# A change to a kernel

A Trainium2 kernel in raw Bass. Each change is traced through the code before it is run; then its result is given, and at the end why.

## The inputs

From the reference program:

~~~python
kernel_name = 'mk_flamingo_gated_d2_seqx_r4_1c288c'
~~~

The reference program's inputs, by name, type and shape:

~~~text
x: float32 [2, 512, 256]
ctx_768: float32 [2, 1024, 192]
mask_BxS2_bk0: bool [2, 1024]
g_xattn: float32 [2]
g_ffn: float32 [2]
L0_xattn_ln_x_g: float32 [192]
L0_xattn_ln_x_b: float32 [192]
L0_xattn_ln_l_g: float32 [256]
L0_xattn_ln_l_b: float32 [256]
L0_xattn_qn_g: float32 [64]
L0_xattn_kn_g: float32 [64]
L0_xattn_Wq: float32 [256, 256]
L0_xattn_Wkv: float32 [512, 192]
L0_xattn_Wlkv: float32 [512, 256]
L0_xattn_Wo: float32 [256, 256]
L0_xattn_bo: float32 [256]
L0_ffn_k0: bool [512, 1024]
L0_ffn_k1: bool [1024, 1024]
L0_ffn_k2: bool [1024, 256]
L0_ffn_s0: float32 []
L0_ffn_s1: float32 []
L0_ffn_s2: float32 []
L1_xattn_Wq: float32 [256, 1024]
L1_xattn_Wk: float32 [192, 1024]
L1_xattn_Wv: float32 [192, 1024]
L1_xattn_Wo: float32 [1024, 256]
L1_xattn_bo: float32 [256]
L1_ffn_gate_w: float32 [16, 256]
L1_ffn_gate_bias: float32 [16]
L1_ffn_w1: float32 [16, 192, 256]
L1_ffn_w2: float32 [16, 256, 192]
L1_ffn_w3: float32 [16, 192, 256]
L1_ffn_ws1: float32 [192, 256]
L1_ffn_ws2: float32 [256, 192]
L1_ffn_ws3: float32 [192, 256]
~~~

## The kernel

This version passes the check below. Parts that the changes do not touch are left out, as marked.

~~~python
from contextlib import ExitStack
import concourse.bass as bass
from concourse import mybir
from concourse.alu_op_type import AluOpType as ALU
F32 = mybir.dt.float32
F32R = mybir.dt.float32r
U8 = mybir.dt.uint8
U32 = mybir.dt.uint32
ACT = mybir.ActivationFunctionType
AX = mybir.AxisListType
P = 128
NB, S, D = 2, 512, 256
KT = D // P
TT = S // P
# ... lines 15 to 17 left out
DH = 64
NK0 = NCTX + S
NK1 = NCTX
HG = 4
# ... lines 22 to 24 left out
FF = 1024
MT = FF // P
E, EI = 16, 192
ET = 26
LN_EPS = 1e-5
SCALE = DH ** -0.5
# ... lines 31 to 36 stand in the diff
W1_COLS = 2048
WE_COLS = 768
CHUNK = 1024
R_LN, R_W, R_XC = 0, 4096, 10240
R_AT = 2048
# ... lines 42 to 44 left out
CONST = ["ln_x_g0", "ln_x_g1", "ln_x_b0", "ln_x_b1", "ln_l_g0", "ln_l_g1", "ln_l_b0", "ln_l_b1",
         "qn", "kn", "s0", "s1", "s2", "gx0", "gx1", "gf0", "gf1"]
# ... lines 47 to 52 left out
def program(nc, stack, x_d, ctx_d, ctxT_d, mask_d, cst_d, bo_d, gbias_d, w0_d, k0_d, k1_d, k2_d, w1_d,
            gw_d, we_d, eye_d, ones_d, iota_d, out_d, comb_d):
    def sb(name, shape, dt=F32):
        return stack.enter_context(nc.sbuf_tensor(name, shape, dt))
    def sem(name):
        return stack.enter_context(nc.semaphore(name))
    R = sb("R", [P, R_COLS], F32R)
# ... lines 60 to 62 left out
    cst = sb("cst", [P, 52])
    half_ones = sb("half_ones", [P, 2])
    tg = sb("tg", [P, 8])
    bo = sb("bo", [P, D])
# ... lines 67 to 72 left out
    FA = sb("FA", [P, 4096])
    FB = sb("FB", [P, 2816])
    wst = sb("wst", [P, 2048])
    LNH0 = R[:, R_LN:R_LN + 1024].rearrange("p (k n) -> p k n", k=KT)
    LNL0 = R[:, R_LN + 1024:R_LN + 2048].rearrange("p (k n) -> p k n", k=KT)
    LNH = R[:, R_LN:R_LN + 2048].rearrange("p (k n) -> p k n", k=KT)
    LNL = R[:, R_LN + 2048:R_LN + 4096].rearrange("p (k n) -> p k n", k=KT)
# ... lines 80 to 83 left out
    xn = FA[:, 1536:2560].rearrange("p (t n) -> p t n", t=TT)
    PS = stack.enter_context(nc.psum_tensor("PS", [P, 8, 512], F32))
    class Attention:
        def __init__(self, layer):
# ... lines 88 to 91 left out
            def take(cols):
                nonlocal at
                at += cols
                return R[:, at - cols:at]
# ... lines 96 to 113 left out
    L0, L1 = Attention(0), Attention(1)
    def key_block(i):
        return (i, slice(0, 512)) if i < 2 else ((i - 2) // 3, slice((i - 2) % 3 * 512, (i - 2) % 3 * 512 + 512))
# ... lines 117 to 119 left out
    h1 = [R[:, 18432 + 8192 * j:18432 + 8192 * (j + 1)].rearrange("p (k n) -> p k n", k=MT) for j in range(2)]
    fw0 = R[:, 34816:36864].rearrange("p (k n) -> p k n", k=KT)
    fw1 = R[:, 36864:38912].rearrange("p (r k n) -> p r k n", r=2, k=MT)
    fh2 = R[:, 38912:40960].rearrange("p (r j n) -> p r j n", r=2, j=2)
    fw2 = R[:, 9216:9728].rearrange("p (r n) -> p r n", r=2)
# ... lines 125 to 131 stand in the diff
    est = wst[:, 0:1536].rearrange("p (r n) -> p r n", r=2)
    silu = FA[:, 0:1024].rearrange("p (r n) -> p r n", r=2)
    hcomb = FA[:, 1024:2048].rearrange("p (r n) -> p r n", r=2)
    hful = FA[:, 2560:3584].rearrange("p (r n) -> p r n", r=2)
    comb = FB[:, 0:2048].rearrange("p (r n) -> p r n", r=2)
    gst = wst[:, 1536:1568]
    names = (
        "x_in0 x_in1 ctx_in mask_in cst_in bo_in w0_in0 w0_in1 w1_in k0_in k1_in0 k1_in1 ctxT_in0 ctxT_in1 gw_in we_in0 we_in1 comb_in0 comb_in1 "
        "comb_out stores zeroed gates bo_gated bo_added w0_split maskbias_ready "
        "ln_var ln_std ln_xn ln_turned ln_aff ln_hi ln_lo cx_var cx_std cx_xn cx_turned cx_aff cx_hi cx_lo "
        "qk0_done qk0_raw qk0_sq qk0_ss qk0_norm qk0_rr qk0_spread qk0_rb qk0_scaled qk0_hi qk0_lo v0_done v0_hi v0_lo "
        "scored maxed expd turned p_hi p_lo pv_done o_tmp o_sum rsum rspread rbc at_norm at_hi at_lo wo_done x_att "
        "q_twice cx_twice pj_done pj_hi pj_lo w1q_split w1o_split xc_hi xc_lo "
        "fw0_ready fw1_ready f1_done f2_done f_act f_hi f_lo f3_done x_ffn "
# ... lines 146 to 151 left out
    class Steps:
        def __init__(self, eng, name):
            self.eng, self.sem, self.base, self.n = eng, s[name], 0, 0
        def __call__(self, ins):
            self.n += 1
            ins.then_inc(self.sem, 1)
        def wait(self):
            self.eng.wait_ge(self.sem, self.base + self.n)
    mm = nc.tensor.matmul
    eye_ap = eye[:, :]
# ... lines 162 to 173 left out
    def wpair(layer, name, kt, width, a, b, rows=P):
# ... lines 175 to 182 left out
    halves = [(slice(0, DH), slice(DH, P)), (slice(DH, P), slice(0, DH))]
    block = stack.enter_context(nc.Block())
    @block.sync
    def _(sp):
        sp.sem_inc(s["f3_done"], AHEAD_F3)
# ... lines 188 to 190 left out
        sp.dma_start(cst[:, 0:NC_], cst_d).then_inc(s["cst_in"], 16)
        sp.dma_start(eye[:, :], eye_d).then_inc(s["cst_in"], 16)
        sp.dma_start(cst[:, 20:36], gbias_d.partition_broadcast(P)).then_inc(s["cst_in"], 16)
        sp.dma_start(cst[:, 36:52], iota_d.partition_broadcast(P)).then_inc(s["cst_in"], 16)
# ... lines 195 to 201 left out
        sp.dma_start(bo[:, :], bo_d[0:1, :].partition_broadcast(P)).then_inc(s["bo_in"], 16)
# ... lines 203 to 209 left out
        sp.wait_ge(s["bo_added"], NB)
        sp.dma_start(bo[:, :], bo_d[1:2, :].partition_broadcast(P)).then_inc(s["bo_in"], 16)
# ... lines 212 to 215 left out
        sp.dma_start(k0b, k0_d.rearrange("(k p) n -> p k n", p=P)).then_inc(s["k0_in"], 16)
# ... lines 217 to 230 left out
        for c in range(2):
            sp.wait_ge(s["xc_lo"], c + 1)
# ... lines 233 to 270 left out
    def _(pool):
        step = Steps(pool, "pool_step")
        g = nc.gpsimd
        def split(hi, lo, src):
            step(g.tensor_scalar(hi, src, 1.0, 0.0, ALU.mult, ALU.add))
            step.wait()
            return g.tensor_tensor(lo, src, hi.bitcast(F32), ALU.subtract)
        def stack_low(c, n):
            return g.tensor_scalar(WH[DC1:P, c:c + n], WL[DC1:P, c:c + n].bitcast(F32), 1.0, 0.0, ALU.mult, ALU.add)
        def copy_queries(L, C, count):
            name = "qk0_hi" if L.layer == 0 else "pj_hi"
            pool.wait_ge(s[name], count)
            for slot in range(HG):
                rows, other = halves[slot % 2]
                pool.sem_inc(s["pool_free"], 1)
                g.tensor_scalar(L.q[other, slot, :], L.q[rows, slot, :].bitcast(F32), 1.0, 0.0, ALU.mult,
                                ALU.add).then_inc(s["q_twice"], 1)
                pool.wait_ge(s["q_twice"], HG * C + slot + 1)
            pool.sem_inc(s["pool_free"], 1)
        g.memset(zero[:, :].bitcast(F32), 0.0).then_inc(s["zeroed"], 1)
        for c in range(W0_COLS // CHUNK):
            pool.wait_ge(s[f"w0_in{c % 2}"], 16 * (c // 2 + 1))
            src = wst[:, (c % 2) * CHUNK:(c % 2) * CHUNK + CHUNK]
            last = split(WH[:, c * CHUNK:(c + 1) * CHUNK], WL[:, c * CHUNK:(c + 1) * CHUNK], src)
            if c == W0["kv"] // CHUNK + 1:
                step(last)
                step.wait()
# ... lines 298 to 301 left out
        for b in range(NB):
            pool.wait_ge(s["ln_xn"], 2 * b + 1)
            pool.wait_ge(s["bo_gated"], 1)
            for t in range(TT):
                last = g.tensor_tensor(x[:, b * TT + t, :], x[:, b * TT + t, :], bo[:, :], ALU.add)
            last.then_inc(s["bo_added"], 1)
            pool.wait_ge(s["cx_hi"], 4 * b + 4)
            pool.wait_ge(s["bo_added"], b + 1)
            g.tensor_scalar(XC0[0][DC1:P, 1, :], XC0[0][0:DC1, 1, :].bitcast(F32), 1.0, 0.0, ALU.mult,
# ... lines 311 to 330 stand in the diff
                pool.wait_ge(s["f3_done"], AHEAD_F3 + 2 * m - 2)
            step(g.tensor_scalar(fw1[:, m % 2].rearrange("p k n -> p (k n)"), k12b[:, m % 2, 0:FF], 2.0, -1.0, ALU.mult, ALU.add))
            step.wait()
            g.tensor_scalar(fw2[:, m % 2], k12b[:, m % 2, FF:FF + D], 2.0, -1.0, ALU.mult, ALU.add).then_inc(s["fw1_ready"], 1)
            if m == 1:
                for c in range(4):
                    kt, h = c // 2, c % 2
                    pool.wait_ge(s[f"ctxT_in{h}"], 16 if kt == 0 else 48)
                    cols = slice(1024 * h, 1024 * h + 1024)
                    split(XC1[0][:, kt, cols], XC1[1][:, kt, cols], FB[:, cols]).then_inc(s["xc_lo"], 1)
# ... lines 341 to 343 left out
                step.wait()
# ... lines 345 to 348 left out
        for b in range(NB):
            pool.wait_ge(s["ln_xn"], 2 * NB + NB + b + 1)
            pool.wait_ge(s["bo_gated"], 2)
            for t in range(TT):
# ... lines 353 to 359 stand in the diff
            pool.wait_ge(s["pj_done"], 28 * i)
            n = W1["wo"]
            pool.sem_inc(s["pool_free"], 1)
            g.tensor_scalar(WH[:, 0:n], wst[:, 0:n], 1.0, 0.0, ALU.mult, ALU.add).then_inc(s["pool_step"], 1)
            pool.wait_ge(s["pool_step"], step.n + 3 * (i - 1) + 1)
            g.tensor_tensor(WL[:, 0:n], wst[:, 0:n], WH[:, 0:n].bitcast(F32), ALU.subtract).then_inc(s["pool_step"], 1)
# ... lines 366 to 370 left out
            copy_queries(L1, 2 * i + 2, 28 * i + 2)
            pool.wait_ge(s["wo_done"], 4 + 4 * i)
            pool.sem_inc(s["pool_free"], 1)
            g.tensor_scalar(WH[:, n:W1_COLS], wst[:, n:W1_COLS], 1.0, 0.0, ALU.mult, ALU.add).then_inc(s["pool_step"], 1)
            pool.wait_ge(s["pool_step"], step.n + 3 * (i - 1) + 3)
            g.tensor_tensor(WL[:, n:W1_COLS], wst[:, n:W1_COLS], WH[:, n:W1_COLS].bitcast(F32),
                            ALU.subtract).then_inc(s["w1o_split"], 1)
            pool.wait_ge(s["w1o_split"], i + 1)
        step.n += 3 * (NG1 - 1)
        copy_queries(L1, 2 * NG1 + 1, 28 * NG1 - 14 + 2)
# ... lines 381 to 384 left out
        with pool.Fori(0, ET // 2) as i:
            for r in range(2):
# ... lines 387 to 389 left out
                g.tensor_scalar(ew[r][0][:, 0:512], est[:, r, 0:512], 1.0, 0.0, ALU.mult, ALU.add).then_inc(s["pool_step"], 1)
                pool.wait_ge(s["pool_step"], base + 4 * i + 2 * r + 1)
                g.tensor_tensor(ew[r][1][:, 0:512], est[:, r, 0:512], ew[r][0][:, 0:512].bitcast(F32),
                                ALU.subtract).then_inc(s["e_split_in"], 1)
                pool.wait_ge(s["e_y"], AHEAD_Y + 4 * i + 2 * r - 2)
                pool.sem_inc(s["pool_free"], 1)
                g.tensor_scalar(ew[r][0][:, 512:768], est[:, r, 512:768], 1.0, 0.0, ALU.mult, ALU.add).then_inc(s["pool_step"], 1)
                pool.wait_ge(s["pool_step"], base + 4 * i + 2 * r + 2)
                g.tensor_tensor(ew[r][1][:, 512:768], est[:, r, 512:768], ew[r][0][:, 512:768].bitcast(F32),
# ... lines 399 to 409 stand in the diff
            G0 = L.ng * UNITS * C if L.layer == 0 else 32 * C + 32
            p, h, qt = u // 8, (u // 2) % 2, ((u // 4) % 2) * 2 + u % 2
            rows = slice(DH * h, DH * h + DH)
            if n == 0:
# ... lines 414 to 416 left out
            tok, keys = slice(qt * P, qt * P + P), slice(n * 512, n * 512 + 512)
# ... lines 418 to 422 left out
        def attention(L, b, C, filler=None):
            U0, K0 = UNITS * C, BLOCKS * C
            G0 = L.ng * UNITS * C if L.layer == 0 else 32 * C + 32
            def turn(u, g_):
# ... lines 427 to 432 left out
                for i in range(4):
                    c = (4 * g_ + i) * P
                    last = nc.tensor.transpose(out[:, i * P:i * P + P], L.probs[:, u % 2, c:c + P], eye_ap)
# ... lines 436 to 471 left out
        def out_rows(C):
            pe.wait_ge(s["rspread"], 2 * C + 2)
            for p in range(2):
                for qt in range(TT):
                    c = 512 * p + P * qt
                    last = mm(PS[:, 2 + 3 * p, qt * P:qt * P + P], FA[:, c:c + P], eye_ap, start=True, stop=True)
                last.then_inc(s["rbc"], 1)
        def out_project(L, C):
            pe.wait_ge(s["at_lo"], 2 * C + 2)
            for w in range(2):
                for e in range(2):
                    tt = 2 * w + e
                    pairs = [(tuple(L.at[j][:, p, tt * P:tt * P + P] for j in range(2)),
                              (WH[:, L.wo + p * D:L.wo + p * D + D], WL[:, L.wo + p * D:L.wo + p * D + D]))
                             for p in range(2)]
                    last = group(PS[:, 6 + w, e * D:e * D + D], three(pairs))
# ... lines 488 to 494 stand in the diff
                for kt in range(2):
                    rows = P if kt == 0 else DC1
                    for t in range(4):
                        last = nc.tensor.transpose(PS[0:rows, 2 + 2 * gg + kt, t * P:t * P + P],
                                                   ctx_v[:, 4 * gg + t, kt * P:kt * P + rows], eye_ap)
                    last.then_inc(s["cx_turned"], 1)
            pe.wait_ge(s["ln_lo"], 2 * b + 2)
# ... lines 502 to 511 left out
            lat = [(LNH0[:, kt, :], LNL0[:, kt, :]) for kt in range(KT)]
            for i in range(8):
                if i >= 4:
                    pe.wait_ge(s["qk0_sq"], 8 * b + i - 3)
                if i < 2:
                    passes = three([(wpair(0, "q", kt, 256, i * P, i * P + P), lat[kt]) for kt in range(KT)])
                else:
# ... lines 519 to 521 left out
                    else:
                        passes = three([(wpair(0, "lkv", kt, 512, p * P, p * P + P), lat[kt]) for kt in range(KT)])
# ... lines 524 to 527 left out
            for t in range(L0.kt):
# ... lines 529 to 532 left out
                else:
                    c = (t - CT) * P
                    passes = three([((LNH0[:, kt, c:c + P], LNL0[:, kt, c:c + P]), wpair(0, "lkv", kt, 512, 256, 512))
                                    for kt in range(KT)])
                group(PS[:, 5 + t % 3, 0:256], passes).then_inc(s["v0_done"], 1)
            for i in range(8):
# ... lines 539 to 541 left out
                for tt in range(TT):
                    c = 1792 + 512 * (i % 2) + tt * P
                    last = mm(PS[:, i % 4, tt * P:tt * P + P], FB[:, c:c + P], eye_ap, start=True, stop=True)
                last.then_inc(s["qk0_rb"], 1)
            pe.wait_ge(s["qk0_lo"], 8 * b + 8)
            pe.wait_ge(s["v0_lo"], 12 * b + 12)
            attention(L0, b, b)
            out_rows(b)
# ... lines 550 to 560 stand in the diff
                      for kt in range(KT) for X in (LNH, LNL)]
            group(PS[:, j % 4, :], passes).then_inc(s["f1_done"], 1)
        pe.wait_ge(s["zeroed"], 1)
        for w in range(4):
            last = mm(PS[:, 4 + w, :], zero[:, :], LNH[:, 0, 0:512], start=True, stop=False, skip_group_check=True)
        pe.wait_ge(s["f_lo"], 2 * MT)
        def ffn2(j, m, r, h):
            if h == 0:
                pe.wait_ge(s["fw1_ready"], m + 1)
            pe.wait_ge(s["f_act"], 2 * MT + j - 3)
            passes = [(fw1[:, r, kt, :], X[:, kt, h * 512:h * 512 + 512]) for kt in range(MT) for X in h1]
            group(PS[:, (2 * r + h) % 4, :], passes).then_inc(s["f2_done"], 1)
        def ffn3(j, r, h):
            pe.wait_ge(s["f_lo"], 2 * MT + j + 1)
# ... lines 575 to 579 left out
            last.then_inc(s["f3_done"], 1)
        ffn2(0, 0, 0, 0)
        with pe.Fori(0, MT // 2 - 1) as i:
            for c in range(4):
                ffn2(4 * i + c + 1, 2 * i + (c + 1) // 2, ((c + 1) // 2) % 2, (c + 1) % 2)
                ffn3(4 * i + c, c // 2, c % 2)
        base = 2 * MT - 4
        for c in range(4):
# ... lines 588 to 603 stand in the diff
                elif j < 6:
                    p, c = (j - 2) // 2, NCTX * b + (j - 2) % 2 * 512
                    passes = context_passes(1, "k", 256, p * P, p * P + P, XC1, c, c + 512, True)
                else:
                    c = NCTX * b + (j - 6) * P
                    passes = context_passes(1, "v", 256, 0, 256, XC1, c, c + P, False)
                    out = out[:, 0:256]
                group(out, passes).then_inc(s["pj_done"], 1)
        def heads(g_, more):
            for b in range(NB):
# ... lines 614 to 616 left out
                def next_projections(u):
# ... lines 618 to 622 left out
                    project(1 - b, J1, range(2) if u == UNITS - 1 else range(2, 4))
                attention(L1, b, C, next_projections if nxt else None)
                if nxt:
                    project(1 - b, J1, range(4, 6))
                out_rows(C)
                if nxt:
                    project(1 - b, J1, range(6, 8))
                    first_scores(C + 1, J1, 0)
                    pe.wait_ge(s["at_norm"], 2 * C + 2)
                    project(1 - b, J1, range(8, 14))
                if b == 0:
                    pe.wait_ge(s["w1o_split"], g_ + 1)
                out_project(L1, C)
                if nxt:
                    first_scores(C + 1, J1, 1)
        def first_scores(C, J1, u):
            if u == 0:
                pe.wait_ge(s["q_twice"], HG * C + HG)
            pe.wait_ge(s["pj_lo"], J1 + (14 if u else 6))
# ... lines 642 to 656 stand in the diff
            c = t * P
            passes = three([((LNH[:, kt, c:c + P], LNL[:, kt, c:c + P]), (gw[0][:, kt, :], gw[1][:, kt, :]))
                            for kt in range(KT)])
            last = group(PS[:, 2, t * E:t * E + E], passes)
        last.then_inc(s["gate_done"], 1)
        for w in range(4):
            last = mm(PS[:, 4 + w, :], zero[:, :], LNH[:, 0, 0:512], start=True, stop=False, skip_group_check=True)
        pe.wait_ge(s["rt_comb"], 1)
        for t in range(NB * TT):
            last = nc.tensor.transpose(PS[0:E, t // TT, (t % TT) * P:(t % TT) * P + P], wst[:, 1600 + t * E:1600 + t * E + E],
                                       eye_ap)
        last.then_inc(s["rt_turned"], 1)
        pe.wait_ge(s["rt_copied"], 2)
        def gate_up(j, tile, r, h):
# ... lines 671 to 673 left out
            for part in (1, 0):
                c = part * 256
                pairs = [((ew[r][0][:, c + kt * P:c + kt * P + P], ew[r][1][:, c + kt * P:c + kt * P + P]),
                          (LNH[:, kt, h * 512:h * 512 + 512], LNL[:, kt, h * 512:h * 512 + 512]))
                         for kt in range(KT)]
# ... lines 679 to 702 left out
    def _(act):
        a_ = nc.scalar.activation
        col = {n: cst[:, i:i + 1] for i, n in enumerate(CONST)}
        def ln_root(n, cols=TT):
            act.wait_ge(s["ln_var"], n)
            a_(rstd[:, 8:8 + cols], rstd[:, 0:cols], ACT.Sqrt).then_inc(s["ln_std"], 1)
# ... lines 709 to 715 stand in the diff
            if u == 0:
                first(act, "rsum", C)
                first(act, "rbc", 2 * C)
            act.wait_ge(s["maxed"], U0 + u + 1)
            first(act, "turned", G0 + L.ng * (u - 1))
            a_(L.probs[:, u % 2, :], L.score[u % 2], ACT.Exp, bias=nmax[:, u % 2:u % 2 + 1], scale=1.0,
               accum_out=sums[:, u:u + 1]).then_inc(s["expd"], 1)
        def attention(L, b, C, filler=None):
            U0, K0 = UNITS * C, BLOCKS * C
            G0 = L.ng * UNITS * C if L.layer == 0 else 32 * C + 32
            def out_copy(k):
# ... lines 727 to 729 left out
                a_(L.tmp[DH * h:DH * h + DH, k % 2, :], PS[0:DH, 7, 0:256], ACT.Copy).then_inc(s["o_tmp"], 1)
            if L.layer == 0:
                exp(L, C, 0)
            for u in range(UNITS + 3):
                if u >= 4 and u % 2 == 0:
                    out_copy(u // 2 - 2)
                if u < UNITS:
                    for g_ in range(L.ng):
# ... lines 738 to 741 left out
                        a_(L.pt[0][:, (u // 2) % 2, 4 * g_:4 * g_ + 4, (u % 2) * P:(u % 2) * P + P],
                           L.turn(u, g_).rearrange("p (t n) -> p t n", t=4), ACT.Copy).then_inc(s["p_hi"], 1)
# ... lines 744 to 747 left out
        def out_hi(L, C):
            for p in range(2):
                act.wait_ge(s["at_norm"], 2 * C + p + 1)
                a_(L.at[0][:, p, :], at32[:, p, :], ACT.Copy).then_inc(s["at_hi"], 1)
        act.wait_ge(s["cst_in"], 80)
        a_(tg[:, 0:4], cst[:, CONST.index("gx0"):CONST.index("gx0") + 4], ACT.Tanh).then_inc(s["gates"], 1)
        for b in range(NB):
            ln_root(2 * b + 1)
            act.wait_ge(s["cx_var"], b + 1)
            a_(rr[:, CT:2 * CT], rr[:, 0:CT], ACT.Sqrt).then_inc(s["cx_std"], 1)
            ln_root(2 * b + 2)
            act.wait_ge(s["ln_turned"], b + 1)
            for kt in range(KT):
                first(act, "qk0_lo", 8 * b)
                a_(FA[:, 2560 + 512 * kt:3072 + 512 * kt], PS[:, kt, :], ACT.Identity,
                   bias=col[f"ln_l_b{kt}"], scale=col[f"ln_l_g{kt}"]).then_inc(s["ln_aff"], 1)
                a_(LNH0[:, kt, :], PS[:, kt, :], ACT.Identity,
                   bias=col[f"ln_l_b{kt}"], scale=col[f"ln_l_g{kt}"]).then_inc(s["ln_hi"], 1)
            for i in range(4):
# ... lines 767 to 770 left out
                src = PS[0:rows, 2 + 2 * gg + kt, :]
                gain = dict(bias=col[f"ln_x_b{kt}"][0:rows], scale=col[f"ln_x_g{kt}"][0:rows])
                a_(FB[0:rows, 1792 + 512 * kt:2304 + 512 * kt], src, ACT.Identity, **gain).then_inc(s["cx_aff"], 1)
                a_(XC0[0][0:rows, kt, gg * 512:gg * 512 + 512], src, ACT.Identity, **gain).then_inc(s["cx_hi"], 1)
            for i in range(8):
                act.wait_ge(s["qk0_done"], 8 * b + i + 1)
                a_(FA[:, 512 * i:512 * i + 512], PS[:, i % 4, :], ACT.Copy).then_inc(s["qk0_raw"], 1)
                first(act, "qk0_ss", 8 * b + i - 1)
                a_(FB[:, 1792 + 512 * (i % 2):2304 + 512 * (i % 2)], PS[:, i % 4, :], ACT.Square).then_inc(s["qk0_sq"], 1)
            act.wait_ge(s["qk0_ss"], 8 * b + 8)
            a_(rr[:, 64:128], PS[:, 4, 0:64], ACT.Sqrt).then_inc(s["qk0_norm"], 1)
            for t in range(L0.kt):
                act.wait_ge(s["v0_done"], 12 * b + t + 1)
                a_(L0.v[:, t, :, 0:DH], PS[:, 5 + t % 3, 0:256].rearrange("p (h c) -> p h c", h=HG),
                   ACT.Copy).then_inc(s["v0_hi"], 1)
            for i in range(8):
                act.wait_ge(s["qk0_scaled"], 8 * b + i + 1)
                p, cols = key_block(i)
                for h, (rows, other) in enumerate(halves):
                    last = a_((L0.q if i < 2 else L0.k)[rows, 2 * p + h, cols], FA[rows, 512 * i:512 * i + 512], ACT.Copy)
# ... lines 791 to 794 left out
        for b in range(NB):
            ln_root(2 * NB + b + 1)
            ln_split(NB + b + 1, b, LNH)
        for j in range(2 * MT):
            act.wait_ge(s["f1_done"], j + 1)
            if j >= 2:
                act.wait_ge(s["f_lo"], j - 1)
            a_(hf[:, j % 2, :], PS[:, j % 4, :], ACT.Relu, scale=tg[:, 4:5]).then_inc(s["f_act"], 1)
        with act.Fori(0, MT // 2) as i:
            for c in range(4):
# ... lines 805 to 824 stand in the diff
        def heads(g_, more):
            for b in range(NB):
                C = 2 * g_ + b + 2
                nxt = b == 0 or more
                J1 = 28 * g_ + 14 * (b + 1)
                def next_projections(u):
                    project_hi(J1, {UNITS: range(2), UNITS + 1: range(2, 4)}.get(u, ()))
                attention(L1, b, C, next_projections if nxt else None)
                if nxt:
                    project_hi(J1, range(4, 10))
                    exp(L1, C + 1, 0)
# ... lines 836 to 842 stand in the diff
        heads(NG1 - 1, False)
        for b in range(NB):
            ln_root(4 * NB + b + 1)
            ln_split(3 * NB + b + 1, b, LNH)
        act.wait_ge(s["gate_done"], 1)
        a_(wst[:, 1728:1856], PS[:, 2, 0:P], ACT.Sigmoid).then_inc(s["gate_sig"], 1)
        with act.Fori(0, ET // 2) as i:
            for c in range(4):
                act.wait_ge(s["g_done"], AHEAD_G + 4 * i + c + 1)
                a_(silu[:, c % 2, :], PS[:, 2 * (c % 2), :], ACT.Silu).then_inc(s["e_silu"], 1)
                act.wait_ge(s["e_full"], 4 * i + c + 1)
                act.wait_ge(s["e_y"], AHEAD_Y + 4 * i + c - 1)
                a_(eh[:, c % 2, 0, :], hful[:, c % 2, :], ACT.Copy).then_inc(s["e_hi"], 1)
    @block.vector
    def _(dve):
        step = Steps(dve, "dve_step")
        v = nc.vector
        def inc(ins, name):
            ins.then_inc(s[name], 1)
        def norm(n, b, src):
            for t in range(TT):
                last = v.bn_stats(st6[:, t, :], src(t))
            step(last)
            step.wait()
            for t in range(TT):
                last = v.bn_aggr(mv[:, t, :], st6[:, t, :])
            step(last)
            step.wait()
            step(v.tensor_scalar(rstd[:, 4:8], mv[:, 0:TT, 1], LN_EPS, None, ALU.add))
            step.wait()
            inc(v.reciprocal(rstd[:, 0:TT], rstd[:, 4:8]), "ln_var")
            dve.wait_ge(s["ln_std"], n)
            for t in range(TT):
                last = v.tensor_scalar(xn[:, t, :], src(t), mv[:, t, 0:1], rstd[:, 8 + t:9 + t], ALU.subtract, ALU.mult)
            inc(last, "ln_xn")
        def x_tiles(b):
            return lambda t: x[:, b * TT + t, :]
        def split_norm(n, b):
# ... lines 881 to 887 stand in the diff
            dve.wait_ge(s["scored"], U0 + u + 1)
            first(dve, "expd", U0 + u - 1)
            if L.layer == 0:
                step(v.tensor_tensor_reduce(L.score[r], L.score[r], maskbias, 1.0, -BIG, ALU.add, ALU.max,
                                            accum_out=nmax[:, 2 + r:3 + r]))
                step.wait()
                inc(v.tensor_scalar(nmax[:, r:r + 1], nmax[:, 2 + r:3 + r], -1.0, None, ALU.mult), "maxed")
            else:
                inc(v.tensor_reduce(nmax[:, r:r + 1], L.score[r], AX.X, ALU.max, negate=True), "maxed")
        def attention(L, b, C, filler=None):
            U0, K0 = UNITS * C, BLOCKS * C
            G0 = L.ng * UNITS * C if L.layer == 0 else 32 * C + 32
            def split(u):
                for g_ in range(L.ng):
# ... lines 902 to 904 left out
                    inc(v.tensor_tensor(lo, turned, hi.bitcast(F32), ALU.subtract), "p_lo")
            def out_sum(k):
# ... lines 907 to 910 left out
                rows = slice(DH * h, DH * h + DH)
                inc(v.tensor_tensor(at32[rows, p, qh * 256:qh * 256 + 256], PS[DH:P, 7, 0:256], L.tmp[rows, k % 2, :],
                                    ALU.add), "o_sum")
            def spread_sums():
                dve.wait_ge(s["expd"], U0 + UNITS)
                inc(v.reciprocal(rr[:, 0:UNITS], sums[:, 0:UNITS]), "rsum")
                dve.wait_ge(s["rsum"], C + 1)
                dve.wait_ge(s["turned"], G0 + L.ng * UNITS)
                for p in range(2):
                    for qh in range(2):
                        src = rr[:, 8 * p + 4 * qh:8 * p + 4 * qh + 4].rearrange("p (h q) -> p q h", h=2)
                        dst = FA[:, 512 * p + 256 * qh:512 * p + 256 * qh + 256].rearrange("p (q h c) -> p q h c", q=2, h=2)
                        last = v.tensor_copy(dst, src.unsqueeze(3).to_broadcast([P, 2, 2, DH]))
                    inc(last, "rspread")
# ... lines 925 to 937 left out
        def out_norm(L, C):
            dve.wait_ge(s["o_sum"], BLOCKS * C + BLOCKS)
            for p in range(2):
                dve.wait_ge(s["rbc"], 2 * C + p + 1)
                inc(v.tensor_tensor(at32[:, p, :], PS[:, 2 + 3 * p, :], at32[:, p, :], ALU.mult), "at_norm")
        def out_lo(L, C):
            for p in range(2):
                dve.wait_ge(s["at_hi"], 2 * C + p + 1)
                inc(v.tensor_tensor(L.at[1][:, p, :], at32[:, p, :], L.at[0][:, p, :].bitcast(F32), ALU.subtract), "at_lo")
        def out_add(L, b, C):
            first(dve, "x_att", 2 * C)
            for w in range(2):
                dve.wait_ge(s["wo_done"], 2 * C + w + 1)
                xt = x[:, b * TT + 2 * w:b * TT + 2 * w + 2, :].rearrange("p t n -> p (t n)")
                inc(v.scalar_tensor_tensor(xt, PS[:, 6 + w, :], tg[:, L.layer:L.layer + 1], xt, ALU.mult, ALU.add), "x_att")
# ... lines 953 to 968 stand in the diff
            step(last)
            dve.wait_ge(s["ln_xn"], 2 * b + 1)
            step.wait()
            for t in range(CT):
                last = v.bn_aggr(mv[:, t, :], st6[:, t, :])
            step(last)
            step.wait()
            step(v.tensor_scalar(rr[:, 2 * CT:3 * CT], mv[:, :, 1], LN_EPS, None, ALU.add))
            step.wait()
            inc(v.reciprocal(rr[:, 0:CT], rr[:, 2 * CT:3 * CT]), "cx_var")
            dve.wait_ge(s["cx_std"], b + 1)
            for t in range(CT):
                last = v.tensor_scalar(ctx_v[:, t, :], ctx_v[:, t, :], mv[:, t, 0:1], rr[:, CT + t:CT + t + 1],
                                       ALU.subtract, ALU.mult)
            inc(last, "cx_xn")
            dve.wait_ge(s["cx_xn"], b + 1)
            norm(2 * b + 2, b, lambda t: xn[:, t, :])
            dve.wait_ge(s["mask_in"], 16 * (b + 1))
            step(v.tensor_scalar(maskbias[:, 0:NCTX], mask8, BIG, -BIG, ALU.mult, ALU.add))
            step(v.memset(maskbias[:, NCTX:NK0], 0.0))
            step.wait()
            inc(v.tensor_copy(nmax[:, 4:5], maskbias[:, 0:1]), "maskbias_ready")
            for kt in range(KT):
                dve.wait_ge(s["ln_hi"], 2 * b + kt + 1)
                inc(v.tensor_tensor(LNL0[:, kt, :], FA[:, 2560 + 512 * kt:3072 + 512 * kt],
                                    LNH0[:, kt, :].bitcast(F32), ALU.subtract), "ln_lo")
            for i in range(4):
                gg, kt = i // 2, i % 2
                rows = P if kt == 0 else DC1
                cols = slice(gg * 512, gg * 512 + 512)
                dve.wait_ge(s["cx_hi"], 4 * b + i + 1)
                inc(v.tensor_tensor(XC0[1][0:rows, kt, cols], FB[0:rows, 1792 + 512 * kt:2304 + 512 * kt],
                                    XC0[0][0:rows, kt, cols].bitcast(F32), ALU.subtract), "cx_lo")
            dve.wait_ge(s["qk0_norm"], b + 1)
            step(v.tensor_scalar(rr[:, 64:128], rr[:, 64:128], 1e-8, None, ALU.max))
            step.wait()
            inc(v.reciprocal(rr[:, 0:64], rr[:, 64:128]), "qk0_rr")
            for t in range(L0.kt):
                dve.wait_ge(s["v0_hi"], 12 * b + t + 1)
                inc(v.tensor_tensor(L0.v[:, t, :, DH:P], PS[:, 5 + t % 3, 0:256].rearrange("p (h c) -> p h c", h=HG),
                                    L0.v[:, t, :, 0:DH].bitcast(F32), ALU.subtract), "v0_lo")
            dve.wait_ge(s["qk0_rr"], b + 1)
            def spread(i):
# ... lines 1012 to 1014 left out
                inc(v.tensor_copy(FB[:, c:c + 512].rearrange("p (n c) -> p n c", c=DH),
                                  rr[:, 8 * i:8 * i + 8].unsqueeze(2).to_broadcast([P, 8, DH])), "qk0_spread")
            spread(0)
            for i in range(8 + 1):
                if i + 1 < 8:
                    spread(i + 1)
                if i < 8:
                    dve.wait_ge(s["qk0_rb"], 8 * b + i + 1)
                    gain = tg[:, 7:8] if i < 2 else cst[:, q_ + 1:q_ + 2]
                    raw = FA[:, 512 * i:512 * i + 512]
                    inc(v.scalar_tensor_tensor(raw, raw, gain, PS[:, i % 4, :], ALU.mult, ALU.mult), "qk0_scaled")
                if i >= 1:
                    dve.wait_ge(s["qk0_hi"], 8 * b + i)
                    p, cols = key_block(i - 1)
                    for h, (rows, other) in enumerate(halves):
                        lo = L0.q_lo[rows, p, cols] if i <= 2 else L0.k[other, 2 * p + h, cols]
                        hi = (L0.q if i <= 2 else L0.k)[rows, 2 * p + h, cols]
                        last = v.tensor_tensor(lo, FA[rows, 512 * (i - 1):512 * i], hi.bitcast(F32), ALU.subtract)
                    inc(last, "qk0_lo")
            dve.wait_ge(s["bo_added"], b + 1)
            attention(L0, b, b)
            out_norm(L0, b)
            out_lo(L0, b)
            out_add(L0, b, b)
        dve.wait_ge(s["x_att"], 4)
        for b in range(NB):
# ... lines 1041 to 1046 stand in the diff
            inc(v.tensor_copy(hi, hf[:, r, :]), "f_hi")
# ... lines 1048 to 1080 stand in the diff
                            ins = v.scalar_tensor_tensor(L1.q_lo[rows, j, :], src[rows, :], SCALE,
                                                         L1.q[rows, 2 * j + h, :].bitcast(F32), ALU.mult, ALU.subtract)
                        else:
                            p, cols = (j - 2) // 2, slice((j - 2) % 2 * 512, (j - 2) % 2 * 512 + 512)
                            ins = v.tensor_tensor(L1.k[other, 2 * p + h, cols], src[rows, :],
                                                  L1.k[rows, 2 * p + h, cols].bitcast(F32), ALU.subtract)
                else:
                    ins = v.tensor_tensor(L1.v[:, j - 6, :, DH:P], src[:, 0:256].rearrange("p (h c) -> p h c", h=HG),
                                          L1.v[:, j - 6, :, 0:DH].bitcast(F32), ALU.subtract)
                inc(ins, "pj_lo")
        def heads(g_, more):
            for b in range(NB):
# ... lines 1093 to 1095 left out
                def next_projections(u):
                    project_lo(J1, {UNITS: range(2), UNITS + 1: range(2, 4)}.get(u, ()))
                attention(L1, b, C, next_projections if nxt else None)
                if nxt:
                    project_lo(J1, range(4, 6))
                out_norm(L1, C)
                if nxt:
                    project_lo(J1, range(6, 8))
                    maximum(L1, C + 1, 0)
                    project_lo(J1, range(8, 10))
                out_lo(L1, C)
# ... lines 1107 to 1113 stand in the diff
        heads(NG1 - 1, False)
        dve.wait_ge(s["x_att"], 4 + 4 * NG1)
        for b in range(NB):
            dve.wait_ge(s["ln_turned"], 3 * NB + b)
            norm(4 * NB + b + 1, b, x_tiles(b))
            split_norm(3 * NB + b + 1, b)
        NT = NB * TT
        dve.wait_ge(s["ln_turned"], 4 * NB)
# ... lines 1122 to 1124 left out
        expert_bias = cst[:, 20:36].unsqueeze(1).to_broadcast([P, NT, E])
        ids = cst[:, 36:52]
        def do(ins):
            step(ins)
            step.wait()
        do(v.tensor_tensor(biased, sig, expert_bias, ALU.add))
# ... lines 1131 to 1140 left out
        do(v.tensor_tensor(grp, top, mid, ALU.add))
# ... lines 1142 to 1152 left out
        do(v.tensor_reduce(rank, FA[:, 384:512].rearrange("p (k n) -> p n k", k=4), AX.X, ALU.add))
        do(v.tensor_scalar(rank, rank, 2.0, None, ALU.is_lt))
        do(v.tensor_scalar(rank, rank, BIG, -BIG, ALU.mult, ALU.add))
        masked = FA[:, 640:768]
        do(v.tensor_tensor(masked.rearrange("p (n j) -> p n j", j=4), FA[:, 0:128].rearrange("p (n j) -> p n j", j=4),
                           rank.unsqueeze(2).to_broadcast([P, 32, 4]), ALU.add))
# ... lines 1159 to 1173 left out
        do(v.tensor_reduce(pick, chosen.rearrange("p t k e -> p t e k"), AX.X, ALU.add))
        do(v.tensor_tensor(pick, pick, sig, ALU.mult))
        den = FA[:, 544:552]
        do(v.tensor_reduce(den, pick, AX.X, ALU.add))
        do(v.tensor_scalar(den, den, 1e-20, None, ALU.add))
        do(v.reciprocal(FA[:, 552:560], den))
        do(v.tensor_scalar(FA[:, 552:560], FA[:, 552:560], 2.5, None, ALU.mult))
        inc(v.tensor_tensor(wst[:, 1600:1728].rearrange("p (t e) -> p t e", t=NT), pick,
                            FA[:, 552:560].unsqueeze(2).to_broadcast([P, NT, E]), ALU.mult), "rt_comb")
        dve.wait_ge(s["rt_turned"], 1)
        for w in range(2):
            inc(v.tensor_copy(FA[0:E, 1024 + 512 * w:1536 + 512 * w], PS[0:E, w, :]), "rt_copied")
        inc(v.memset(FA[0:2 * ET - 3 * E, 2560:3584], 1.0), "rt_copied")
# ... lines 1187 to 1199 left out
def kernel(**inputs):
# ... lines 1201 to 1204 left out
    def pack(*parts):
        out = []
        for w in parts:
            rows, cols = w.shape
# ... lines 1209 to 1233 left out
    cst = np.stack([column(a["L0_xattn_ln_x_g"][:128]), column(a["L0_xattn_ln_x_g"][128:]),
# ... lines 1235 to 1258 left out
~~~

## The check

Each version is built for the chip and then run in the instruction-level simulator with its race detector on. The run must end, and the outputs must be finite and agree with the reference within bounds. A version can fail by a data race, a semaphore race, a deadlock, NaN or inf, wrong values, a read of memory that it has not written, or a refusal by the build. The simulator fills memory that was never written with NaN and refuses most reads of bytes that still belong to an earlier tile.

## Change 1, to the kernel above

~~~diff
--- before.py
+++ after.py
@@ -31,6 +31,9 @@
 BIG = 3.0e38
 PROJ_BANKS = [0, 1, 3, 4, 0, 1, 3, 4, 2, 5, 3, 4, 2, 5]
 AHEAD_F3, AHEAD_Y, AHEAD_G = 2, 4, 4
+FIRST_ORDER = [2, 3, 4, 5, 6, 7, 8, 9, 10, 11, 12, 13, 0, 1]
+FIRST_BANKS = [0, 1, 2, 3, 0, 1, 2, 3, 0, 1, 2, 3, 2, 3]
+LN_BANKS = [(0, 1), (6, 7)]
 W0 = {"q": 0, "lkv": 512, "kv": 1536, "wo": 2560}
 W0_COLS = 3072
 W1 = {"q": 0, "k": 512, "v": 1024, "wo": 1536}
@@ -125,7 +128,6 @@
     hf = FA[:, 0:1024].rearrange("p (r n) -> p r n", r=2)
     k0b = FA[:, 2560:3584].bitcast(U8).rearrange("p (k n) -> p k n", k=4)
     k12b = FB[:, 2048:2688].bitcast(U8).rearrange("p (r n) -> p r n", r=2)
-    k0t = FA[:, 3584:4096]
     ew = [[R[:, R_W + 1536 * r + 768 * j:R_W + 1536 * r + 768 * (j + 1)] for j in range(2)] for r in range(2)]
     eh = R[:, 18432:20480].rearrange("p (r j n) -> p r j n", r=2, j=2)
     gw = [R[:, 20480 + 32 * j:20512 + 32 * j].rearrange("p (k n) -> p k n", k=KT) for j in range(2)]
@@ -311,20 +313,8 @@
                             ALU.add).then_inc(s["cx_twice"], 1)
             pool.wait_ge(s["cx_twice"], b + 1)
             copy_queries(L0, b, 8 * b + 2)
-        pool.wait_ge(s["k0_in"], 16)
         pool.wait_ge(s["at_lo"], 4)
         pool.wait_ge(s["wo_done"], 4)
-        for kt in range(KT):
-            for h in range(2):
-                cols = slice(512 * h, 512 * h + 512)
-                step(g.tensor_scalar(k0t, k0b[:, KT + kt, cols], -2.0, None, ALU.mult))
-                step.wait()
-                step(g.tensor_scalar(fw0[:, kt, cols], k0b[:, kt, cols], 2.0, None, ALU.mult))
-                step.wait()
-                last = g.tensor_tensor(fw0[:, kt, cols], fw0[:, kt, cols].bitcast(F32), k0t, ALU.add)
-                step(last)
-                step.wait()
-        g.tensor_scalar(fw0[:, 0, 0:1], fw0[:, 0, 0:1].bitcast(F32), 1.0, None, ALU.mult).then_inc(s["fw0_ready"], 1)
         for m in range(MT):
             pool.wait_ge(s[f"k1_in{m % 2}"], 32 * (m // 2 + 1))
             if m >= 2:
@@ -353,7 +343,7 @@
                 last = g.tensor_tensor(x[:, b * TT + t, :], x[:, b * TT + t, :], bo[:, :], ALU.add)
             last.then_inc(s["bo_added"], 1)
         pool.wait_ge(s["bo_added"], 2 * NB)
-        copy_queries(L1, 2, 2)
+        copy_queries(L1, 2, 14)
         with pool.Fori(1, NG1) as i:
             copy_queries(L1, 2 * i + 1, 28 * i - 14 + 2)
             pool.wait_ge(s["w1_in"], 16 * i + 16)
@@ -399,11 +389,11 @@
                                 ALU.subtract).then_inc(s["e_split_out"], 1)
     @block.tensor
     def _(pe):
-        def ln_turn(n, double):
+        def ln_turn(n, banks=(0, 1)):
             pe.wait_ge(s["ln_xn"], n)
             for kt in range(KT):
                 for t in range(TT):
-                    last = nc.tensor.transpose(PS[:, kt, t * P:t * P + P], xn[:, t, kt * P:kt * P + P], eye_ap)
+                    last = nc.tensor.transpose(PS[:, banks[kt], t * P:t * P + P], xn[:, t, kt * P:kt * P + P], eye_ap)
             last.then_inc(s["ln_turned"], 1)
         def scores(L, C, u, n):
             U0 = UNITS * C
@@ -488,7 +478,7 @@
                 last.then_inc(s["wo_done"], 1)
         pe.wait_ge(s["cst_in"], 80)
         for b in range(NB):
-            ln_turn(2 * b + 2, True)
+            ln_turn(2 * b + 2)
             pe.wait_ge(s["cx_xn"], b + 1)
             ctx_v = FA[:, 0:CT * DC].rearrange("p (t n) -> p t n", t=CT)
             for gg in range(2):
@@ -550,11 +540,12 @@
             out_project(L0, b)
         pe.wait_ge(s["x_att"], 4)
         for b in range(NB):
-            ln_turn(2 * NB + b + 1, False)
-            pe.wait_ge(s["ln_lo"], 2 * NB + 2 * (b + 1))
-        pe.wait_ge(s["fw0_ready"], 1)
+            ln_turn(2 * NB + b + 1, LN_BANKS[b])
+        pe.wait_ge(s["fw0_ready"], KT)
         for j in range(2 * MT):
-            m, h = j // 2, j % 2
+            h, m = j // MT, j % MT
+            if m == 0:
+                pe.wait_ge(s["ln_lo"], 2 * NB + 2 * (h + 1))
             if j >= 4:
                 pe.wait_ge(s["f_act"], j - 3)
             passes = [(fw0[:, kt, m * P:m * P + P], X[:, kt, h * 512:h * 512 + 512])
@@ -588,16 +579,12 @@
             if c < 3:
                 ffn2(base + c + 1, MT - 2 + (c + 1) // 2, (c + 1) // 2, (c + 1) % 2)
             ffn3(base + c, c // 2, c % 2)
-        pe.wait_ge(s["x_ffn"], 1)
-        for b in range(NB):
-            ln_turn(3 * NB + b + 1, False)
-            pe.wait_ge(s["ln_lo"], 4 * NB + 2 * (b + 1))
-        pe.wait_ge(s["xc_lo"], 4)
-        def project(b, J0, jobs):
-            for j in jobs:
-                if j >= 4:
-                    pe.wait_ge(s["pj_lo"], J0 + j - 3)
-                out = PS[:, PROJ_BANKS[j], :]
+        def project(b, J0, jobs, order=range(14), banks=PROJ_BANKS):
+            for n in jobs:
+                j = order[n]
+                if n >= 4:
+                    pe.wait_ge(s["pj_lo"], J0 + n - 3)
+                out = PS[:, banks[n], :]
                 if j < 2:
                     passes = three([(wpair(1, "q", kt, 256, j * P, j * P + P),
                                      (LNH[:, kt, b * S:b * S + S], LNL[:, kt, b * S:b * S + S])) for kt in range(KT)])
@@ -642,15 +629,25 @@
             for n in range(L1.nb):
                 scores(L1, C, u, n)
         pe.wait_ge(s["w1q_split"], 1)
-        project(0, 0, range(14))
+        pe.wait_ge(s["xc_lo"], 4)
+        pe.wait_ge(s["f_act"], 4 * MT)
+        project(0, 0, range(12), FIRST_ORDER, FIRST_BANKS)
+        pe.wait_ge(s["pj_lo"], 10)
+        ln_turn(3 * NB + 1, LN_BANKS[0])
+        pe.wait_ge(s["ln_lo"], 4 * NB + 2)
+        project(0, 0, range(12, 14), FIRST_ORDER, FIRST_BANKS)
+        pe.wait_ge(s["x_ffn"], NB)
+        ln_turn(3 * NB + 2, LN_BANKS[1])
+        pe.wait_ge(s["pj_lo"], 14)
         first_scores(NB, 0, 0)
         first_scores(NB, 0, 1)
+        pe.wait_ge(s["ln_lo"], 4 * NB + 4)
         with pe.Fori(0, NG1 - 1) as g_:
             heads(g_, True)
         heads(NG1 - 1, False)
         pe.wait_ge(s["x_att"], 4 + 4 * NG1)
         for b in range(NB):
-            ln_turn(4 * NB + b + 1, False)
+            ln_turn(4 * NB + b + 1, LN_BANKS[b])
             pe.wait_ge(s["ln_lo"], 6 * NB + 2 * (b + 1))
         pe.wait_ge(s["gw_split"], 1)
         for t in range(NB * TT):
@@ -709,7 +706,7 @@
         def ln_split(n, b, dst):
             act.wait_ge(s["ln_turned"], n)
             for kt in range(KT):
-                a_(dst[:, kt, b * S:b * S + S], PS[:, kt, :], ACT.Copy).then_inc(s["ln_hi"], 1)
+                a_(dst[:, kt, b * S:b * S + S], PS[:, LN_BANKS[b][kt], :], ACT.Copy).then_inc(s["ln_hi"], 1)
         def exp(L, C, u):
             U0 = UNITS * C
             G0 = L.ng * UNITS * C if L.layer == 0 else 32 * C + 32
@@ -805,20 +802,18 @@
                 act.wait_ge(s["f2_done"], 4 * i + c + 1)
                 act.wait_ge(s["f_lo"], 2 * MT + 4 * i + c - 1)
                 a_(hf[:, c % 2, :], PS[:, c, :], ACT.Relu, scale=tg[:, 5:6]).then_inc(s["f_act"], 1)
-        for b in range(NB):
-            ln_root(3 * NB + b + 1)
-            ln_split(2 * NB + b + 1, b, LNH)
-        def project_hi(J0, jobs):
-            for j in jobs:
-                act.wait_ge(s["pj_done"], J0 + j + 1)
-                src = PS[:, PROJ_BANKS[j], :]
+        def project_hi(J0, jobs, order=range(14), banks=PROJ_BANKS):
+            for n in jobs:
+                j = order[n]
+                act.wait_ge(s["pj_done"], J0 + n + 1)
+                src = PS[:, banks[n], :]
                 if j < 6:
                     for h, (rows, other) in enumerate(halves):
                         if j < 2:
                             ins = a_(L1.q[rows, 2 * j + h, :], src[rows, :], ACT.Copy, scale=SCALE)
                         else:
-                            p, n = (j - 2) // 2, (j - 2) % 2
-                            ins = a_(L1.k[rows, 2 * p + h, n * 512:n * 512 + 512], src[rows, :], ACT.Copy)
+                            p, c = (j - 2) // 2, (j - 2) % 2 * 512
+                            ins = a_(L1.k[rows, 2 * p + h, c:c + 512], src[rows, :], ACT.Copy)
                 else:
                     ins = a_(L1.v[:, j - 6, :, 0:DH], src[:, 0:256].rearrange("p (h c) -> p h c", h=HG), ACT.Copy)
                 ins.then_inc(s["pj_hi"], 1)
@@ -836,7 +831,13 @@
                 out_hi(L1, C)
                 if nxt:
                     project_hi(J1, range(10, 14))
-        project_hi(0, range(14))
+        project_hi(0, range(4), FIRST_ORDER, FIRST_BANKS)
+        ln_root(3 * NB + 1)
+        project_hi(0, range(4, 12), FIRST_ORDER, FIRST_BANKS)
+        ln_split(2 * NB + 1, 0, LNH)
+        ln_root(3 * NB + 2)
+        project_hi(0, range(12, 14), FIRST_ORDER, FIRST_BANKS)
+        ln_split(2 * NB + 2, 1, LNH)
         exp(L1, NB, 0)
         with act.Fori(0, NG1 - 1) as g_:
             heads(g_, True)
@@ -881,7 +882,7 @@
             for kt in range(KT):
                 dve.wait_ge(s["ln_hi"], 2 * (n - 1) + kt + 1)
                 cols = slice(b * S, b * S + S)
-                inc(v.tensor_tensor(LNL[:, kt, cols], PS[:, kt, :], LNH[:, kt, cols].bitcast(F32), ALU.subtract), "ln_lo")
+                inc(v.tensor_tensor(LNL[:, kt, cols], PS[:, LN_BANKS[b][kt], :], LNH[:, kt, cols].bitcast(F32), ALU.subtract), "ln_lo")
         def maximum(L, C, u):
             U0 = UNITS * C
             r = u % 2
@@ -953,16 +954,18 @@
         dve.wait_ge(s["cst_in"], 80)
         dve.wait_ge(s["gates"], 1)
         s0 = CONST.index("s0")
-        step(v.tensor_scalar(tg[:, 4:6], cst[:, s0:s0 + 2], 2.0, None, ALU.mult))
+        step(v.tensor_scalar(tg[:, 4:5], cst[:, s0:s0 + 1], 4.0, None, ALU.mult))
+        step(v.tensor_scalar(tg[:, 5:6], cst[:, s0 + 1:s0 + 2], 2.0, None, ALU.mult))
         step(v.tensor_tensor(tg[:, 6:7], cst[:, s0 + 2:s0 + 3], tg[:, 2:3], ALU.mult))
         q_ = CONST.index("qn")
         step(v.tensor_scalar(tg[:, 7:8], cst[:, q_:q_ + 1], SCALE, None, ALU.mult))
-        dve.wait_ge(s["bo_in"], 16)
-        inc(v.tensor_scalar(bo[:, :], bo[:, :], tg[:, 0:1], None, ALU.mult), "bo_gated")
         ctx_v = FA[:, 0:CT * DC].rearrange("p (t n) -> p t n", t=CT)
         for b in range(NB):
             dve.wait_ge(s[f"x_in{b}"], 16)
             norm(2 * b + 1, b, x_tiles(b))
+            if b == 0:
+                dve.wait_ge(s["bo_in"], 16)
+                inc(v.tensor_scalar(bo[:, :], bo[:, :], tg[:, 0:1], None, ALU.mult), "bo_gated")
             dve.wait_ge(s["ctx_in"], 16 * (b + 1))
             for t in range(CT):
                 last = v.bn_stats(st6[:, t, :], ctx_v[:, t, :])
@@ -1041,6 +1044,8 @@
             if b:
                 dve.wait_ge(s["ln_turned"], NB + b)
             norm(2 * NB + b + 1, b, x_tiles(b))
+            dve.wait_ge(s["k0_in"], 16)
+            inc(v.tensor_tensor(fw0[:, b, :], k0b[:, b, :], k0b[:, KT + b, :], ALU.subtract), "fw0_ready")
             split_norm(NB + b + 1, b)
         def ffn_split(j, r, hi, lo):
             dve.wait_ge(s["f_act"], j + 1)
@@ -1048,33 +1053,24 @@
             dve.wait_ge(s["f_hi"], j + 1)
             inc(v.tensor_tensor(lo, hf[:, r, :], hi.bitcast(F32), ALU.subtract), "f_lo")
         for j in range(2 * MT):
-            m, h = j // 2, j % 2
-            ffn_split(j, h, h1[0][:, m, h * 512:h * 512 + 512], h1[1][:, m, h * 512:h * 512 + 512])
+            h, m = j // MT, j % MT
+            ffn_split(j, j % 2, h1[0][:, m, h * 512:h * 512 + 512], h1[1][:, m, h * 512:h * 512 + 512])
         with dve.Fori(0, MT // 2) as i:
             for c in range(4):
                 dve.wait_ge(s["f3_done"], AHEAD_F3 + 4 * i + c - 1)
                 ffn_split(2 * MT + 4 * i + c, c % 2, fh2[:, c % 2, 0, :], fh2[:, c % 2, 1, :])
-        dve.wait_ge(s["f3_done"], AHEAD_F3 + 2 * MT)
-        def x_update(gate, name):
-            for w in range(4):
+        def x_update(gate, name, banks=range(4)):
+            for w in banks:
                 xt = x[:, 2 * w:2 * w + 2, :].rearrange("p t n -> p (t n)")
                 last = v.scalar_tensor_tensor(xt, PS[:, 4 + w, :], tg[:, gate:gate + 1], xt, ALU.mult, ALU.add)
                 if name == "out_ready":
                     last.then_inc(s[name], 2)
             return last
-        inc(x_update(6, "x_ffn"), "x_ffn")
-        dve.wait_ge(s["bo_in"], 32)
-        inc(v.tensor_scalar(bo[:, :], bo[:, :], tg[:, 1:2], None, ALU.mult), "bo_gated")
-        dve.wait_ge(s["x_ffn"], 1)
-        for b in range(NB):
-            dve.wait_ge(s["ln_turned"], 2 * NB + b)
-            norm(3 * NB + b + 1, b, x_tiles(b))
-            split_norm(2 * NB + b + 1, b)
-        dve.wait_ge(s["bo_added"], 2 * NB)
-        def project_lo(J0, jobs):
-            for j in jobs:
-                dve.wait_ge(s["pj_hi"], J0 + j + 1)
-                src = PS[:, PROJ_BANKS[j], :]
+        def project_lo(J0, jobs, order=range(14), banks=PROJ_BANKS):
+            for n in jobs:
+                j = order[n]
+                dve.wait_ge(s["pj_hi"], J0 + n + 1)
+                src = PS[:, banks[n], :]
                 if j < 6:
                     for h, (rows, other) in enumerate(halves):
                         if j < 2:
@@ -1107,7 +1103,24 @@
                 if nxt:
                     project_lo(J1, range(10, 14))
                 out_add(L1, b, C)
-        project_lo(0, range(14))
+        dve.wait_ge(s["bo_in"], 32)
+        inc(v.tensor_scalar(bo[:, :], bo[:, :], tg[:, 1:2], None, ALU.mult), "bo_gated")
+        def ffn_out(b):
+            dve.wait_ge(s["f3_done"], AHEAD_F3 + 2 * MT - 1 + b)
+            inc(x_update(6, "x_ffn", range(2 * b, 2 * b + 2)), "x_ffn")
+        ffn_out(0)
+        dve.wait_ge(s["x_ffn"], 1)
+        dve.wait_ge(s["ln_turned"], 2 * NB)
+        norm(3 * NB + 1, 0, x_tiles(0))
+        project_lo(0, range(4), FIRST_ORDER, FIRST_BANKS)
+        ffn_out(1)
+        project_lo(0, range(4, 12), FIRST_ORDER, FIRST_BANKS)
+        split_norm(2 * NB + 1, 0)
+        dve.wait_ge(s["x_ffn"], 2)
+        norm(3 * NB + 2, 1, x_tiles(1))
+        project_lo(0, range(12, 14), FIRST_ORDER, FIRST_BANKS)
+        split_norm(2 * NB + 2, 1)
+        dve.wait_ge(s["bo_added"], 2 * NB)
         maximum(L1, NB, 0)
         with dve.Fori(0, NG1 - 1) as g_:
             heads(g_, True)
~~~

### Trace

1. Hunks in order.
- Constants `FIRST_ORDER`, `FIRST_BANKS`, `LN_BANKS` are new.
- `k0t` is dropped; Pool's fw0 build and its `k0_in` wait are removed.
- Pool's first L1 `copy_queries` waits for `pj_hi` 14 instead of 2.
- `ln_turn` takes banks, (0,1) or (6,7).
- PE's first FFN pass runs half by half, `fw0_ready` is waited to KT, and `ln_lo` is waited per half.
- PE `project` takes an order and banks. The first projection is split around two `ln_turn` calls, with waits on `xc_lo`, `f_act`, `pj_lo`, `ln_lo`, `x_ffn`.
- ACT `ln_split` and `project_hi` get the same banks and order, and their calls are interleaved.
- DVE: `split_norm` banks, `tg[:, 4:5]` scale 4, `bo_gated` later, fw0 built there, `ffn_split` index, `x_update` per half, interleaved tail.

2. fw0 values. Before: 2·k0b[kt] − 2·k0b[KT+kt], with Relu scale 2·s0. Now: `v.tensor_tensor(fw0[:, b, :], k0b[:, b, :], k0b[:, KT + b, :], ALU.subtract)` with 4·s0. The product is the same. Shapes are [128,1024] on each side, and b runs over 0,1 = KT. VectorE converts u8 on read and computes in fp32; both inputs are SBUF at the same start partition. The row is written after `k0_in` 16. Is fw0's region free? DVE has passed `x_att` 4, which follows `wo_done` 4, so layer-0 attention is finished. PE waits `fw0_ready` 2; both increments come from DVE, the second after norm b=1 and before `split_norm`. This closes. The lines that load k0b's FA columns are partly left out; their guards are unchanged.

3. `tg` and `bo`. `tg` 4 and 5 are steps, and the first `norm` waits all steps before `ln_var`, so ACT's later reads are ordered. `bo_gated` 1 now comes after norm(1); Pool waits `ln_xn` 1 and `bo_gated` 1, and neither needs Pool, so no cycle forms.

4. FFN norms. PE waits `x_att` 4, so banks 6,7 have been read by `out_add`. `ln_turn(5,(0,1))` gives `ln_turned` 3; ACT `ln_split(3,0)` reads 0,1; DVE waits `ln_hi` 5,6 and gives `ln_lo` 6. DVE norm(6) waits `ln_turned` 3 before rewriting xn. `ln_turn(6,(6,7))` gives 4. f1 job j=0 writes bank 0 after `ln_lo` 6. Job 8 (h=1, m=0) waits `ln_lo` 8. The zeroing matmuls on banks 4..7 follow job 15, so bank 6,7 readers are done. No conflict.

5. f1 loop. j=0: h 0, m 0; j=7: m 7; j=8: h 1, m 0; j=15: h 1, m 7. ACT writes `hf[:, j % 2]`; DVE now reads r = j%2 and stores to h1 at the same h, m. ACT's `f_lo` j−1 wait matches slot j−2. PE's bank j%4 waits `f_act` j−3, the read of job j−4. Good.

6. Half updates. `ffn_out(0)` waits f3_done 2+15 = 17. The PE loop's last calls are c=2 (h=0) and c=3 (h=1), so at 17 job 14, the last of half 0, is complete; the Trainium skill's TensorE page says matmuls start and complete in program order. Does job 15 write banks 4,5? The body of `ffn3` is left out. The x update ties bank 4+w to tiles 2w, 2w+1, and half 0 is tiles 0..3, so half 0 is banks 4,5, and a half-1 job has nothing to add there. `ffn_out(1)` waits 18. PE makes only 16 increments, so 17 cannot be met without the sync engine's 2.

7. First projection. PE waits `w1q_split`, `xc_lo` 4, `f_act` 32 = 16+16. Jobs n=0..11 are k and v only (j=2..13) and read XC1 and weights, not LNH. They use banks n%4, disjoint from banks 4..7 under DVE's update. n=4 waits `pj_lo` 1; n=11 waits 8, covering n=7. ACT writes L1.k and L1.v after `pj_done` 1. Could that land on h1, fh2 or fw1 still in use? PE finishes in order, so all ffn2 and ffn3 reads precede it, and `f_lo`, `fw1_ready` precede those. Closed.

8. `pe.wait_ge(s["pj_lo"], 10)` covers n=8 (bank 0) and n=9 (bank 1). `ln_turn(7,(0,1))` then writes these. Next, n=12 and 13 write banks 2,3, whose earlier users are n=10, 11, needing `pj_lo` 11 and 12; the internal waits give only 9 and 10. Is this a race? Between them stands `pe.wait_ge(s["ln_lo"], 4 * NB + 2)`. DVE issues `split_norm(5, 0)` after `project_lo(0, range(4, 12))`, on a queue the PSUM page calls strict FIFO, and its `ln_hi` 9 comes from ACT after `project_hi` up to n=11. Furthermore DVE's own `pj_lo` 12 operation precedes `ln_lo` 9 and 10. The reads of banks 2,3 are covered.

9. Cycle check in the tail.
- DVE `ffn_out(0)`, norm(7) needs ACT `ln_root(7)`, after pj_hi 4, after PE n=3: none waits on `pj_lo`.
- DVE lo 0..3, `ffn_out(1)`, lo 4..11; ACT hi 4..11; PE n=4..11 alternate.
- PE `ln_turn(7)`: `ln_turned` 5; ACT `ln_split(5)`: `ln_hi` 10; DVE `ln_lo` 10; PE n=12,13.
- ACT `ln_root(8)` needs DVE `ln_var` 8, after `x_ffn` 2, which holds. DVE norm(8) gives `ln_xn` 8, then lo 12,13.
- PE `x_ffn` 2, `ln_turn(8,(6,7))`: `ln_turned` 6; ACT `ln_split(6)`, DVE `split_norm(6)`: `ln_lo` 12.
- No circle. norm(8)'s overwrite of xn follows `ln_hi` 10, which follows `ln_turned` 5.

10. Pool. It adds bo to x tiles 0..3 at `ln_xn` 7 and tiles 4..7 at 8, with `bo_gated` 2. DVE's `ffn_out(1)` touches tiles 4..7 only, before norm(8). `copy_queries(L1, 2, 14)` waits `pj_hi` 14, since q is now n=12,13. `bo_added` 4 depends on norm(8). `q_twice` reaches 12, as `first_scores` wants. Later counts start at 16 with q first again.

11. `first_scores` runs while banks 6,7 may still be read. The score banks are left out, but the steady loop writes score 0 between projections on banks 2,5,3,4 and before `out_project` on 6,7, which fits banks 0,1 and then 3,4. Banks 0,1 were released by `ln_lo` 10; bank 3 by `pj_lo` 14; bank 4 by `x_ffn`. `heads` starts after `ln_lo` 12.

12. Names and final norms. The renamed `c` in ACT avoids overwriting loop variable n. Last norms: `ln_turn(9,(0,1))`, `ln_turn(10,(6,7))` after all `x_att`; `ln_lo` 14, 16 before bank 2 and banks 4..7 are written. Counts agree.

13. Weighing: no fault follows from the printed lines. The riskiest access is PE's write of banks 2,3 at n=12,13, closed by the `ln_lo` 10 wait. The remaining doubt is in left-out waits on `x_ffn` or `fw0_ready`, whose totals rose to 2, and in the unseen score banks. The forecast is a pass.

Verdict before the run: it passes the check (chance of passing: 86 in 100).

### Result

The version passed the check.

## Why change 1 passed

A near version failed with a data race:

~~~text
RaceCondition: Single-core race (core 0)
READ(R) without proper synchronization with prior op WRITE(R) which is DVE instruction #603, but this READ is only synchronized with DVE instructions through #602.
Prior Instruction I-8232 : DVE TensorScalarPtr wait:S[pj_hi]>=13 out=[dt.float32r@R_set+24576:[[40960, 64], [1, 512]]] in=[dt.float32@PS_set+1024:[[4096, 64], [1, 512]], 0.125, dt.float32@R_set+18432:[[40960, 64], [1, 512]]] op0=AluOpType.mult reverse0=False op1=AluOpType.subtract reverse1=False apply_transpose=False is_tensor_scalar_addr=False is_scalar_tensor_tensor=True is_tensor_tensor_scan=False negate_second_output=False 
[cut]
~~~

From that version to this one:

~~~diff
--- before.py
+++ after.py
@@ -639,6 +639,8 @@
         pe.wait_ge(s["x_ffn"], NB)
         ln_turn(3 * NB + 2, LN_BANKS[1])
+        pe.wait_ge(s["pj_lo"], 14)
         first_scores(NB, 0, 0)
         first_scores(NB, 0, 1)
+        pe.wait_ge(s["ln_lo"], 4 * NB + 4)
         with pe.Fori(0, NG1 - 1) as g_:
             heads(g_, True)
~~~

The fragile place is the first score product, which must read `L1.q_lo` (the lines of `scores` that name its operands are left out). `first_scores` waits `pe.wait_ge(s["pj_lo"], J1 + (14 if u else 6))`, so with `J1` 0 and `u` 0 it waits for 6. In the usual order the queries are jobs 0 and 1, so 6 covers them. `FIRST_ORDER` puts them at n=12 and 13, so their low parts are complete only at `pj_lo` 13 and 14. `q_twice` 12 covers only the high parts and their copies, and `ln_xn` 8 is signalled by DVE before `project_lo(0, range(12, 14), ...)`.

The near version lacked `pe.wait_ge(s["pj_lo"], 14)`. Its message names DVE #603, which waits `pj_hi` 13, reads PS offset 1024 (bank 2) and scales by 0.125. That is the first-half `q_lo` write of n=12. The reader is synchronized only through #602, which is likely the `ln_xn` 8 instruction. The reader is not named in the part of the message shown; it is likely a PE score matmul. The added wait orders both query jobs before it.

The added `ln_lo` 12 wait likewise orders the second half of LNH/LNL, and the reads of banks 6 and 7, before `heads`; its absence alone was not run. The rule, that a read must be ordered after the write, comes from the message; the counts come from the code.

On a chip. No chip run of this version is shown, and a pass in the simulator leaves that open.

The trace in hindsight. The forecast rested on steps 8 to 11, whose counts hold: `ln_lo` 10 covers the bank 2 and 3 reads, and `q_twice` reaches 12. The main risk was missed. Step 11 credits `pj_lo` 14 with releasing bank 3 only, and no step compares the inner wait of 6 with queries now finishing at 13 and 14. Step 10 follows only the high parts. Step 13 ranks banks 2 and 3 as riskiest, while the near run broke on `q_lo`. Step 6 inferred the banks of `ffn3`, and step 11 the score banks, from left-out lines. The pass shows no race there in the simulator, and settles the doubt about left-out `x_ffn` and `fw0_ready` waits for that run.

To carry over. When a change reorders jobs that share one counting semaphore, recompute for every consumer which operand each fixed count now covers, high and low parts separately, as with `pj_lo` 6 in `first_scores`.
